# A change to a kernel

A Trainium2 kernel in raw Bass. Each change is traced through the code before it is run; then its result is given, and at the end why.

## The inputs

The reference program's inputs, by name, type and shape:

~~~text
x: float32 [4, 256, 256]
ctx_512: float32 [4, 256, 64]
L0_attn_w_q: float32 [128, 256]
L0_attn_w_k: float32 [128, 256]
L0_attn_w_v: float32 [128, 256]
L0_attn_w_o: float32 [256, 128]
L0_attn_gate: float32 [1]
L0_attn_M: float32 [128, 128]
L0_attn_z: float32 [128]
L0_xattn_W_k: float32 [64, 64]
L0_xattn_b_k: float32 [64]
L0_xattn_ln_gamma: float32 [256]
L0_xattn_ln_beta: float32 [256]
L0_ffn_weight: float32 [256, 256]
L1_attn_Wq: float32 [256, 1024]
L1_attn_Wk: float32 [256, 1024]
L1_attn_Wv: float32 [256, 2048]
L1_attn_Wg: float32 [256, 2048]
L1_attn_Ws: float32 [256, 1024]
L1_attn_Wo: float32 [2048, 256]
L1_attn_g_norm_weight: float32 [128]
L1_xattn_Wq: float32 [2048, 256]
L1_xattn_w_kc_q: float32 [16, 128, 192]
L1_xattn_w_kc_kv: float32 [16, 128, 64]
L1_xattn_W_qr: float32 [16, 192, 64]
L1_xattn_W_kr: float32 [16, 64, 64]
L1_xattn_Wo: float32 [256, 2048]
L1_ffn_wa: float32 [256, 16]
L1_ffn_rg: float32 [16, 256, 128]
L1_ffn_rgb: float32 [16, 128]
L1_ffn_rw1: float32 [16, 256, 128]
L1_ffn_rb1: float32 [16, 128]
L1_ffn_rw2: float32 [16, 128, 256]
L1_ffn_rb2: float32 [16, 256]
L1_ffn_sg: float32 [2, 256, 128]
L1_ffn_sgb: float32 [2, 128]
L1_ffn_sw1: float32 [2, 256, 128]
L1_ffn_sb1: float32 [2, 128]
L1_ffn_sw2: float32 [2, 128, 256]
L1_ffn_sb2: float32 [2, 256]
~~~

## The kernel

This version passes the check below. Parts that the changes do not touch are left out, as marked.

~~~python
from contextlib import ExitStack
import numpy as np
import concourse.bass as bass
from concourse import mybir
F32 = mybir.dt.float32
F32R = mybir.dt.float32r
BF16 = mybir.dt.bfloat16
ALU = mybir.AluOpType
ACT = mybir.ActivationFunctionType
AX = mybir.AxisListType
ds = bass.ds
P = 128
# ... lines 13 to 39 left out
    def before(self, name, i=0):
        bank, count, per = self.at[name]
        return count if per is None else i * per[bank] + count
    def after(self, name, i=0):
# ... lines 44 to 57 left out
    def step(self, ins):
        ins.then_inc(self.sem, 1)
        self.n += 1
        self.last = (self.sem, self.now())
    def mark(self, ins, sem, value):
        ins.then_inc(sem, 1)
        self.last = (sem, value)
# ... lines 65 to 74 left out
def decoder_kernel(nc, t, out):
    B, S, D = t["x"].shape
    NT = B * S // P
    TB = S // P
    NTOK = B * S
    C = D // P
    HALF = 512
# ... lines 82 to 111 left out
    D_BODY = (["q0", "q1", "k0", "k1", "em0", "em1", "v0", "v1", "cu0", "cu1",
# ... lines 113 to 122 left out
    E_BODY = ["sc00", "sc01", "sc10", "sc11", "pt00", "pt01", "sc20", "sc21", "cx0", "pt10", "pt11", "sc30", "sc31",
              "cx1", "pt20", "pt21", "q0", "cx2", "pt30", "pt31", "q1", "cx3"]
    E_BODY = ["e." + n for n in E_BODY]
    banks.loop(E_BODY, PAIRS, not_in_last=("e.q0", "e.q1"))
# ... lines 127 to 134 left out
    with ExitStack() as ctx:
# ... lines 136 to 140 left out
        X = sb("X", [P, NT, D])
# ... lines 142 to 195 left out
        amin = carve(4, HALF)
# ... lines 197 to 259 left out
        F_COLS = 2 * C * P
        assert 2 * F_COLS + C * (2 * DC + E) <= O_AT
        T_AT = 2 * F_COLS
        TS = split_view(T_AT, C, 2 * DC)
        WR = split_view(T_AT + C * 2 * DC, C, E)
        at[0] = 0
        CT = carve(PAIRS, NTOK)
        QE = carve(NTOK)
        PX = carve(2, 2, TB, S)
        PXT = carve(2, 2, TB, S)
        nmx = carve(NT, 2)
# ... lines 271 to 286 left out
        comb_dram = nc.dram_tensor("comb_by_expert", [NE, NTOK], F32, kind="Internal").ap()
# ... lines 288 to 345 left out
        emax_ready = sem("emax_ready")
# ... lines 347 to 354 left out
        def _(sp):
            xv = t["x"].rearrange("b (h p) d -> p (b h) d", p=P)
            for half in range(2):
                tt = slice(half * NT // 2, (half + 1) * NT // 2)
                sp.dma_start(X[:, tt, :], xv[:, tt, :]).then_inc(loaded_x[half], 16)
# ... lines 360 to 464 left out
            for b in range(B):
                tt = slice(b * TB, (b + 1) * TB)
                sp.wait_ge(x_final, b + 1)
                sp.dma_start(ov[:, tt, :], X[:, tt, :]).then_inc(stored, 16)
            sp.wait_ge(stored, 16 * B)
        @block.tensor
        def _(pe):
# ... lines 472 to 475 left out
            def full(ins, name):
                ins.then_inc(filled[banks.bank(name)], 1)
            def evac(name, i=0):
                pe.wait_ge(evacuated[banks.bank(name)], banks.after(name, i))
# ... lines 480 to 514 left out
            for n, q in enumerate("qk"):
                for half in range(2):
                    name = f"a{q}{half}"
                    pb = fill(name)
                    for c in range(C):
                        last = pe.matmul(pb, WT[:, 2 * n + c, :], HT[:, c, half * HALF:(half + 1) * HALF],
# ... lines 521 to 535 left out
            for half in range(2):
                name = f"kvT{half}"
                pb = fill(name)
                full(pe.matmul(pb[0:DC, :], wkT, ctxT[:, half * HALF:(half + 1) * HALF], start=True, stop=True), name)
# ... lines 540 to 645 left out
            def project_half_T(name, w, half, i=0):
                pb = fill(f"{name}{half}", i)
                for c in range(C):
                    last = product(pb, [v[:, c, :] for v in w], [h[:, c, half * HALF:(half + 1) * HALF] for h in (HTH, HTL)],
# ... lines 650 to 654 left out
            def slot_attention_trip(i, last_trip=False):
# ... lines 656 to 734 left out
                def slots_T(g):
                    pb = fill(f"d.pt{g}", i)
# ... lines 737 to 739 left out
                    full(last, f"d.pt{g}")
# ... lines 741 to 765 left out
                for name, next_in_bank in (("q0", "cu0"), ("q1", "cu1"), ("k0", "g0"), ("k1", "g1"), ("v0", "wot"), ("v1", "at0")):
# ... lines 767 to 775 left out
                for g in range(2):
# ... lines 777 to 780 left out
                    evac(f"d.pt{g}", i)
# ... lines 782 to 785 left out
                    else:
# ... lines 787 to 792 left out
                        if not last_trip:
# ... lines 794 to 806 left out
            slot_attention_trip(PAIRS - 1, last_trip=True)
# ... lines 808 to 810 left out
            def context_attention_trip(i, last_trip=False):
                def e_scores(b, h):
                    name = f"e.sc{b}{h}"
# ... lines 814 to 817 left out
                    for n in range(TB):
                        last = pe.matmul(pb[:, n * S:(n + 1) * S], QE[rows, tile(b * TB + n)], krT[rows, b * S:(b + 1) * S],
                                         start=True, stop=True)
                    full(last, name)
                def e_probs_T(b, h):
                    name = f"e.pt{b}{h}"
# ... lines 824 to 830 left out
                def e_context(b):
                    name = f"e.cx{b}"
                    pb = fill(name, i)
                    evac(f"e.pt{b}0", i)
                    evac(f"e.pt{b}1", i)
                    for h in range(2):
                        for c in range(TB):
                            last = pe.matmul(pb[h * DC:(h + 1) * DC, 0:S], kr[:, b * TB + c, 0, :], PXT[:, b % 2, h, c, :],
                                             start=(c == 0), stop=(c == TB - 1))
                    full(last, name)
                e_step = {"sc": e_scores, "pt": e_probs_T, "cx": e_context}
                for name in E_BODY:
                    if name[2:3] == "q":
                        if not last_trip:
# ... lines 845 to 847 left out
                    elif name[2:4] in e_step:
# ... lines 849 to 860 left out
            context_attention_trip(PAIRS - 1, last_trip=True)
# ... lines 862 to 902 left out
            def experts_trip(i, first_trip=False):
                for e in range(2):
                    pe.wait_ge(lo_ready[f"f{e}"], i + 1)
                    for x in range(2):
                        for half in range(2):
                            name = f"f.{'gu'[x]}{half}{e}"
                            pb = fill(name, i)
                            for c in range(C):
                                last = product(pb, [w[:, e, x, c, :] for w in FGU],
                                               [h[:, c, half * HALF:(half + 1) * HALF] for h in (HTH, HTL)],
# ... lines 913 to 929 left out
        def _(act):
            own = Steps(act, act_steps)
            def full(name, i=0):
                act.wait_ge(filled[banks.bank(name)], banks.after(name, i))
                return ps[:, banks.bank(name), :]
            def evac(ins, name, i=0):
                own.mark(ins, evacuated[banks.bank(name)], banks.after(name, i))
            roots, norms = [0], [0]
            def inverse_root(batches=range(B)):
# ... lines 939 to 943 left out
                own.mark(act.activation(guess[:, tt], nt[:, tt], ACT.Exp, scale=-0.5), guess_ready, roots[0])
            def normalize_odd(k, batches=range(B)):
                norms[0] += 1
                act.wait_ge(nmr_ready, norms[0])
                for b in batches:
                    n = 2 * b + 1
                    own.mark(act.activation(HN[:, n, :], X[:, n, :], ACT.Identity, bias=nmr[:, n:n + 1],
                                              scale=rstd[:, n:n + 1]), h_odd, k * B + b + 1)
# ... lines 952 to 962 left out
            own.mark(act.activation(gg[:, 0:1], gg[:, 0:1], ACT.Exp, scale=-1.0), gate_ready, 1)
            for half, name in enumerate(("w0", "w1")):
                evac(act.copy(WT[:, half * 4:half * 4 + 4, :].rearrange("p a b -> p (a b)"), full(name)), name)
            for half, name in enumerate(("ctx0", "ctx1")):
                evac(act.copy(ctxT[0:DC, half * HALF:(half + 1) * HALF], full(name)[0:DC, :]), name)
# ... lines 968 to 975 left out
            for half in range(2):
                evac(act.copy(kvT[:, half * HALF:(half + 1) * HALF], full(f"kvT{half}")[0:DC, :]), f"kvT{half}")
# ... lines 978 to 981 left out
            for half in range(2):
                evac(act.copy(krT[:, half * HALF:(half + 1) * HALF], full(f"kr{half}")), f"kr{half}")
# ... lines 984 to 996 left out
            for g, group in enumerate(GROUPS):
                act.wait_ge(simnorm_ready, g + 1)
                for b in group:
                    pb = full(f"bs{b}")
                    for n in range(TB):
                        k = b * TB + n
                        ins = act.activation(SIM[:, k, :], pb[:, n * S:(n + 1) * S], ACT.Identity,
                                             bias=nmr[:, k:k + 1], scale=rstd[:, k:k + 1])
# ... lines 1005 to 1034 left out
            def exp_s(name, i, trip):
                for g in range(2):
                    act.wait_ge(evacuated[banks.bank(f"{name}{g}")], banks.after(f"{name}{g}", i))
                    et = ET[:, g * HALF:(g + 1) * HALF]
                    own.mark(act.activation(et, et, ACT.Exp), em_exp, trip * 2 + (g + 1))
            def slot_attention_trip(i, last_trip=False):
                for half in range(2):
                    evac(act.copy(qT[:, half * HALF:(half + 1) * HALF], full(f"d.q{half}", i)), f"d.q{half}", i)
# ... lines 1043 to 1050 left out
                for g in range(2):
                    rc = RC[:, 4 * g:4 * g + 4, :].rearrange("p a b -> p (a b)")
                    own.mark(act.activation(rc, rc, ACT.Exp, scale=-1.0), rc_ready, i * 2 + (g + 1))
# ... lines 1054 to 1057 left out
                if not last_trip:
# ... lines 1059 to 1064 left out
                def exp_slots(g):
                    act.wait_ge(ok_shifted, i * 2 + (g + 1))
                    pm = PM[:, 4 * g:4 * g + 4, :]
                    own.mark(act.activation(pm, pm, ACT.Exp, scale=M ** -0.5), ok_exp, i * 2 + (g + 1))
                def root_mean_squares(b):
# ... lines 1070 to 1081 left out
                    own.mark(act.activation(rmsl[:, sl], rmsl[:, sl], ACT.Exp, scale=-0.5), rms_guess, i * B + (b + 1))
# ... lines 1083 to 1090 left out
                evac(act.copy(PT[:, 0:HALF], full("d.pt0", i)), "d.pt0", i)
                exp_slots(1)
                root_mean_squares(0)
                evac(act.copy(PT[:, HALF:], full("d.pt1", i)), "d.pt1", i)
# ... lines 1095 to 1101 left out
                if not last_trip:
# ... lines 1103 to 1113 left out
                if not last_trip:
# ... lines 1115 to 1122 left out
            slot_attention_trip(PAIRS - 1, last_trip=True)
# ... lines 1124 to 1131 left out
            split_t = lambda i: Tall[:, ds(i, 1), :, :].rearrange("p i c n -> p (i c n)")
            split_hi("t", T_AT, Tall[:, 0].rearrange("p c n -> p (c n)"), 1)
            split_ht_hi(4)
            evac(act.copy(QE[:, 0:HALF], full("first_q0")), "first_q0")
            def context_attention_trip(i, last_trip=False):
                def e_exp(b, h):
                    pb = full(f"e.sc{b}{h}", i)
                    act.wait_ge(emax_ready, i * 8 + (2 * b + h + 1))
                    for n in range(TB):
                        k = b * TB + n
                        ins = act.activation(PX[:, b % 2, h, n, :], pb[:, n * S:(n + 1) * S], ACT.Exp, bias=nmx[:, k, h:h + 1],
                                             accum_out=esum[:, k, h:h + 1])
                        if n == TB - 1:
                            evac(ins, f"e.sc{b}{h}", i)
                        else:
                            own.step(ins)
                for name in E_BODY:
                    kind, at_ = name[2:4], name[4:]
                    if kind == "sc":
                        e_exp(int(at_[0]), int(at_[1]))
                    elif kind == "pt" and at_[1] == "0":
                        b = int(at_[0])
                        evac(act.copy(PXT[:, b % 2, 0, :, :].rearrange("p a b -> p (a b)"), full(name, i)), name, i)
                    elif kind == "cx":
                        b = int(at_)
                        dst = CT[:, ds(i, 1), b * S:(b + 1) * S].rearrange("p i s -> p (i s)")
                        evac(act.copy(dst, full(name, i)[:, 0:S]), name, i)
                    elif kind == "q0" and not last_trip:
                        evac(act.copy(QE[:, 0:HALF], full(name, i)), name, i)
                    if name == "e.sc11" and not last_trip:
                        split_hi("t", T_AT, split_t(i + 1), i + 2)
# ... lines 1163 to 1166 left out
            context_attention_trip(PAIRS - 1, last_trip=True)
# ... lines 1168 to 1171 left out
            split_hi("r", T_AT + C * 2 * DC, flat(wr), 1)
            normalize(5)
            evac(act.activation(AFF.rearrange("p a b -> p (a b)"), full("lg")[:, 0:NT * E], ACT.Sigmoid), "lg")
            def experts_trip(i, last_trip=False):
                def split_yc_hi(e):
                    for half in range(2):
                        sl = slice(half * HALF, (half + 1) * HALF)
                        act.wait_ge(yc_ready, i * 4 + (2 * e + half + 1))
                        own.mark(act.copy(OH[:, e, sl], YC[:, e, sl]), yc_hi, i * 4 + (2 * e + half + 1))
                def split_in_hi(e):
                    if not last_trip:
# ... lines 1183 to 1185 left out
                for e in range(2):
                    act.wait_ge(loaded_fb[e], i * 32 + 32)
                    for half in range(2):
                        name = f"f.g{half}{e}"
                        evac(act.activation(Y[:, e, half * HALF:(half + 1) * HALF], full(name, i), ACT.Gelu,
# ... lines 1191 to 1201 left out
            experts_trip(F_TRIPS - 1, last_trip=True)
# ... lines 1203 to 1208 left out
        def _(dve):
            own = Steps(dve, dve_steps)
            def full(name, i=0):
                dve.wait_ge(filled[banks.bank(name)], banks.after(name, i))
                return ps[:, banks.bank(name), :]
            def evac(ins, name, i=0):
                own.mark(ins, evacuated[banks.bank(name)], banks.after(name, i))
# ... lines 1216 to 1231 left out
            def layer_norm(k, batches=range(B)):
                norms[0] += 1
                tt = slice(batches[0] * TB, (batches[-1] + 1) * TB)
                for n in range(tt.start, tt.stop):
                    own.step(dve.bn_stats(st6[:, n, :], X[:, n, :]))
# ... lines 1237 to 1243 left out
                for b in batches:
                    n = 2 * b
                    own.mark(dve.tensor_scalar(HN[:, n, :], X[:, n, :], rstd[:, n:n + 1], nmr[:, n:n + 1],
# ... lines 1247 to 1277 left out
            for n in range(4):
                name = f"a{'qk'[n // 2]}{n % 2}"
                dve.wait_ge(aexp_ready, n + 1)
                dst = (SQ, SK)[n // 2][:, (n % 2) * HALF:(n % 2 + 1) * HALF]
# ... lines 1282 to 1284 left out
            own.mark(dve.tensor_reduce(col[:, 0:1], wf, AX.XY, ALU.add, apply_absolute_value=True), wabs_ready, 1)
# ... lines 1286 to 1325 left out
            def add_to_x(name, b, i=0):
                xb = X[:, b * TB:(b + 1) * TB, :].rearrange("p n d -> p (n d)")
                evac(dve.tensor_tensor(xb, full(name, i), xb, ALU.add), name, i)
            for name in A_ORDER:
# ... lines 1330 to 1332 left out
                elif name[:2] == "ml" and n % TB == TB - 1:
                    gated_outputs(n // TB)
                elif name[:2] == "ax":
# ... lines 1336 to 1350 left out
            for b in range(B):
# ... lines 1352 to 1359 left out
                own.mark(dve.tensor_reduce(col[:, NT + b * TB:NT + (b + 1) * TB], SIM[:, sl, :], AX.X, ALU.max,
                                             negate=True), simmax_ready, b + 1)
            def add_attended(b):
# ... lines 1363 to 1366 left out
                for n in range(b * TB, (b + 1) * TB):
                    own.step(dve.scalar_tensor_tensor(out=X[:, n, :], in0=SIM[:, n, :],
                                                      scalar=col[:, 2 * NT + n:2 * NT + n + 1], in1=X[:, n, :],
                                                      op0=ALU.mult, op1=ALU.add))
            def quantize(g):
# ... lines 1372 to 1377 left out
                own.step(dve.tensor_reduce(amax, HN[:, tt, :], AX.X, ALU.max, apply_absolute_value=True))
# ... lines 1379 to 1400 left out
            def add_fed(group):
                for b in group:
                    for n in range(b * TB, (b + 1) * TB):
                        ins = dve.scalar_tensor_tensor(out=X[:, n, :],
                                                       in0=full(f"cy{b}")[:, (n % TB) * D:(n % TB + 1) * D],
                                                       scalar=col[:, 4 * NT + n:4 * NT + n + 1], in1=X[:, n, :],
# ... lines 1407 to 1417 left out
            def split_lo(name, at_col, raw, count):
                cols = slice(at_col, at_col + raw.shape[-1])
                dve.wait_ge(hi_ready[name], count)
                own.mark(dve.tensor_tensor(WL[:, cols], raw, WH32[:, cols], ALU.subtract), lo_ready[name], count)
# ... lines 1422 to 1429 left out
            split_lo("sv", SV_AT, flat(wsv[:]), 1)
            split_ht_lo(3)
            split_lo("qk", QK_AT, flat(wqk[:]), 1)
            split_lo("g", G_AT, flat(wg[:]), 1)
            def clip_s(name, i=0):
                for g in range(2):
                    evac(dve.tensor_scalar(ET[:, g * HALF:(g + 1) * HALF], full(f"{name}{g}", i), 32.0, -32.0,
                                           ALU.min, ALU.max), f"{name}{g}", i)
            def slot_attention_trip(i, last_trip=False):
                for half in range(2):
                    evac(dve.tensor_copy(kT[:, half * HALF:(half + 1) * HALF], full(f"d.k{half}", i)), f"d.k{half}", i)
# ... lines 1441 to 1446 left out
                def softmax_in(g):
# ... lines 1448 to 1455 left out
                    own.step(dve.tensor_reduce(mx, heads, AX.X, ALU.max))
# ... lines 1457 to 1464 left out
                def softmax_sums(g):
                    s8 = slice(8 * g, 8 * g + 8)
                    heads = PM[:, 4 * g:4 * g + 4, :].rearrange("p n (h m) -> p (n h) m", h=2)
                    own.step(dve.tensor_reduce(slotsum[:, s8], heads, AX.X, ALU.add))
# ... lines 1469 to 1489 left out
                    for j in range(4):
                        n, h = b * TB + j // 2, j % 2
                        hv = slice(h * DV, (h + 1) * DV)
                        ins = dve.scalar_tensor_tensor(out=SG[:, n, hv], in0=pb[:, j * DV:(j + 1) * DV],
                                                       scalar=coef[:, b * 4 + j:b * 4 + j + 1], in1=SG[:, n, hv],
                                                       op0=ALU.mult, op1=ALU.mult)
                        if j == 3:
                            evac(ins, f"d.o{b}", i)
                        else:
                            own.step(ins)
                for j in range(4):
                    mask("at", ATd, j)
                softmax_in(0)
                for j in range(4, 6):
                    mask("at", ATd, j)
                softmax_out(0)
                for j in range(6, 8):
                    mask("at", ATd, j)
                softmax_sums(0)
                softmax_in(1)
                for j in range(2):
                    mask("bt", BTd, j)
                softmax_out(1)
                for j in range(2, 4):
                    mask("bt", BTd, j)
                softmax_sums(1)
                gate_outputs(0)
                gate_outputs(1)
                for j in range(4, 8):
                    mask("bt", BTd, j)
                split_outputs_lo(0)
                split_outputs_lo(1)
                if not last_trip:
                    split_lo("sv", SV_AT, flat(wsv[:]), i + 2)
                    split_lo("qk", QK_AT, flat(wqk[:]), i + 2)
                split_lo("o", O_AT, flat(wo[:]), i + 1)
                gate_outputs(2)
                gate_outputs(3)
                if not last_trip:
                    clip_s("d.s", i)
                for b in range(2, B):
                    split_outputs_lo(b)
                if not last_trip:
                    split_lo("g", G_AT, flat(wg[:]), i + 2)
                for batches in ((0, 1), (2, 3)):
                    for b in batches:
                        add_to_x(f"d.dx{b}", b, i)
                    if last_trip:
                        own.settle()
                        layer_norm(4, batches)
            clip_s("first_s")
            dve.wait_ge(loaded_gnorm, 16)
            with dve.Fori(0, PAIRS - 1) as i:
                own.enter(i, 2 * (1 + 3) + 4 * (2 + 3))
                slot_attention_trip(i)
                own.leave(PAIRS - 1)
            slot_attention_trip(PAIRS - 1, last_trip=True)
            def add_and_normalize(step, k):
                for batches in ((0, 1), (2,), (3,)):
                    for b in batches:
                        add_to_x(f"{step}{b}", b)
                    own.settle()
                    layer_norm(k, batches)
                    split_ht_lo(k, batches)
            split_t = lambda i: Tall[:, ds(i, 1), :, :].rearrange("p i c n -> p (i c n)")
            split_lo("t", T_AT, Tall[:, 0].rearrange("p c n -> p (c n)"), 1)
            split_ht_lo(4)
            own.mark(dve.tensor_copy(col[:, 0:1], col[:, 1:2]), x_after_d, 1)
            evac(dve.tensor_copy(QE[:, HALF:], full("first_q1")), "first_q1")
            def context_attention_trip(i, last_trip=False):
                def scale(b, h):
                    name = f"e.sc{b}{h}"
                    dve.wait_ge(evacuated[banks.bank(name)], banks.after(name, i))
                    es = esum[:, b * TB:(b + 1) * TB, h]
                    own.step(dve.reciprocal(es, es))
                    own.settle()
                    for n in range(TB):
                        px = PX[:, b % 2, h, n, :]
                        ins = dve.tensor_scalar(px, px, esum[:, b * TB + n, h:h + 1], None, ALU.mult)
                        if n == 0:
# ... lines 1570 to 1591 stand in the diff
                own.leave(PAIRS - 1)
            context_attention_trip(PAIRS - 1, last_trip=True)
            for e in range(2):
                split_lo(f"f{e}", e * F_COLS, fgu[:, e].rearrange("p x c f -> p (x c f)"), 1)
            split_lo("r", T_AT + C * 2 * DC, flat(wr), 1)
            add_and_normalize("ex", 5)
            dve.wait_ge(loaded_router, 16 * 4)
            dve.wait_ge(evacuated[banks.bank("lg")], banks.after("lg"))
            revb = rev.unsqueeze(1).to_broadcast([P, NT, E])
            bcast = lambda v: v.unsqueeze(2).to_broadcast([P, NT, E])
            src = AFF
            for k in range(2):
                best, first = tk[:, 2 * k, :], tk[:, 2 * k + 1, :]
                pick = TK[:, k, :, :]
                own.step(dve.tensor_reduce(best, src, AX.X, ALU.max))
                own.settle()
                own.step(dve.tensor_tensor(pick, src, bcast(best), ALU.is_equal))
                own.settle()
                own.step(dve.tensor_tensor(pick, pick, revb, ALU.mult))
                own.settle()
                own.step(dve.tensor_reduce(first, pick, AX.X, ALU.max))
                own.settle()
                own.step(dve.tensor_tensor(pick, pick, bcast(first), ALU.is_equal))
                own.settle()
                if k == 0:
                    own.step(dve.scalar_tensor_tensor(out=TK[:, 2, :, :], in0=pick, scalar=-4.0, in1=AFF, op0=ALU.mult,
                                                      op1=ALU.add))
                    own.settle()
                    src = TK[:, 2, :, :]
            own.step(dve.tensor_tensor(tk[:, 4, :], tk[:, 0, :], tk[:, 2, :], ALU.add))
            own.settle()
            own.step(dve.reciprocal(tk[:, 4, :], tk[:, 4, :]))
            own.settle()
            for k in range(2):
                own.step(dve.tensor_tensor(tk[:, 2 * k, :], tk[:, 2 * k, :], tk[:, 4, :], ALU.mult))
            own.settle()
            for k in range(2):
                own.step(dve.tensor_tensor(TK[:, k, :, :], TK[:, k, :, :], bcast(tk[:, 2 * k, :]), ALU.mult))
            own.step(dve.memset(CB[:, :, E:NE], 1.0))
            own.settle()
            own.mark(dve.tensor_tensor(CB[:, :, 0:E], TK[:, 0, :, :], TK[:, 1, :, :], ALU.add), shares_ready, 1)
            evac(dve.tensor_copy(CBT[:, 0:HALF], full("cb0")[0:NE, :]), "cb0")
            evac(dve.tensor_copy(CBT[:, HALF:], full("cb1")[0:NE, :]), "cb1")
            own.settle()
            own.mark(dve.tensor_copy(col[:, 0:1], col[:, 1:2]), comb_ready, 1)
            own.step(dve.tensor_tensor(X[:], X[:], HN[:], ALU.add))
            def experts_trip(i, last_trip=False):
                def split_yc_lo(e):
                    for half in range(2):
                        sl = slice(half * HALF, (half + 1) * HALF)
                        count = i * 4 + (2 * e + half + 1)
                        dve.wait_ge(yc_hi, count)
                        own.mark(dve.tensor_tensor(OL[:, e, sl], YC[:, e, sl], OH32[:, e, sl], ALU.subtract), yc_lo, count)
                for e in range(2):
                    dve.wait_ge(loaded_fb[e], i * 32 + 32)
                    for half in range(2):
                        sl = slice(half * HALF, (half + 1) * HALF)
                        g_name, name = f"f.g{half}{e}", f"f.u{half}{e}"
                        dve.wait_ge(evacuated[banks.bank(g_name)], banks.after(g_name, i))
                        evac(dve.scalar_tensor_tensor(out=YC[:, e, sl], in0=full(name, i), scalar=fub[:, e], in1=Y[:, e, sl],
                                                      op0=ALU.add, op1=ALU.mult), name, i)
                        if half == 0:
                            dve.wait_ge(loaded_bc[e], i * 16 + 16)
                        own.settle()
                        own.mark(dve.tensor_tensor(YC[:, e, sl], YC[:, e, sl], BC[:, e, sl], ALU.mult), yc_ready,
                                   i * 4 + (2 * e + half + 1))
                    if e == 0:
                        for o in range(2):
                            split_lo(f"fo{o}", O_AT + o * D, fo[:, o, :], i + 1)
                    split_yc_lo(e)
                if not last_trip:
                    for e in range(2):
                        split_lo(f"f{e}", e * F_COLS, fgu[:, e].rearrange("p x c f -> p (x c f)"), i + 2)
            with dve.Fori(0, F_TRIPS - 1) as i:
                experts_trip(i)
            experts_trip(F_TRIPS - 1, last_trip=True)
            dve.wait_ge(experts_out, F_TRIPS)
            for b in range(B):
                xb = X[:, b * TB:(b + 1) * TB, :].rearrange("p n d -> p (n d)")
                own.mark(dve.tensor_tensor(xb, ps[:, banks.bank(f"acc{b}"), :], xb, ALU.add), x_final, b + 1)
# ... lines 1672 to 1685 left out
def kernel(**inputs):
# ... lines 1687 to 1693 left out
    aps = {n: nc.dram_tensor(f"in_{n}", a.shape, _mybir.dt.from_np(a.dtype), kind="ExternalInput").ap()
           for n, a in arrays.items()}
    shape = arrays["x"].shape
    out = nc.dram_tensor("out_x", shape, _mybir.dt.float32, kind="ExternalOutput").ap()
# ... lines 1698 to 1700 left out
~~~

## The check

Each version is built for the chip and then run in the instruction-level simulator with its race detector on. The run must end, and the outputs must be finite and agree with the reference within bounds. A version can fail by a data race, a semaphore race, a deadlock, NaN or inf, wrong values, a read of memory that it has not written, or a refusal by the build. The simulator fills memory that was never written with NaN and refuses most reads of bytes that still belong to an earlier tile.

## Change 1, to the kernel above

~~~diff
--- before.py
+++ after.py
@@ -1570,22 +1570,21 @@
                             own.step(ins)
                         else:
                             own.mark(ins, px_scaled, i * 8 + (2 * b + h + 1))
-                for name in E_BODY:
-                    kind, at_ = name[2:4], name[4:]
-                    b = int(at_[0]) if at_ else None
-                    if kind == "sc":
-                        h = int(at_[1])
-                        own.mark(dve.tensor_reduce(nmx[:, b * TB:(b + 1) * TB, h], full(name, i).rearrange("p (n s) -> p n s", n=TB),
-                                                     AX.X, ALU.max, negate=True), emax_ready, i * 8 + (2 * b + h + 1))
-                        if h == 1:
-                            scale(b, 0)
-                            scale(b, 1)
-                    elif kind == "pt" and at_[1] == "1":
-                        evac(dve.tensor_copy(PXT[:, b % 2, 1, :, :].rearrange("p a b -> p (a b)"), full(name, i)), name, i)
-                    elif kind == "q1" and not last_trip:
-                        evac(dve.tensor_copy(QE[:, HALF:], full(name, i)), name, i)
-                    if name == "e.sc20" and not last_trip:
-                        split_lo("t", T_AT, split_t(i + 1), i + 2)
+                def negated_max(b, h):
+                    name = f"e.sc{b}{h}"
+                    own.mark(dve.tensor_reduce(nmx[:, b * TB:(b + 1) * TB, h], full(name, i).rearrange("p (n s) -> p n s", n=TB),
+                                               AX.X, ALU.max, negate=True), emax_ready, i * 8 + (2 * b + h + 1))
+                def probs_T(b, h):
+                    name = f"e.pt{b}{h}"
+                    evac(dve.tensor_copy(PXT[:, b % 2, h, :, :].rearrange("p a b -> p (a b)"), full(name, i)), name, i)
+                for step, b, h in ((negated_max, 0, 0), (negated_max, 0, 1), (scale, 0, 0), (negated_max, 1, 0), (scale, 0, 1),
+                                   (negated_max, 1, 1), (scale, 1, 0), (probs_T, 0, 1), (scale, 1, 1), (negated_max, 2, 0),
+                                   (negated_max, 2, 1), (scale, 2, 0), (probs_T, 1, 1), (scale, 2, 1), (negated_max, 3, 0),
+                                   (negated_max, 3, 1), (scale, 3, 0), (probs_T, 2, 1), (scale, 3, 1), (probs_T, 3, 1)):
+                    step(b, h)
+                if not last_trip:
+                    split_lo("t", T_AT, split_t(i + 1), i + 2)
+                    evac(dve.tensor_copy(QE[:, HALF:], full("e.q1", i)), "e.q1", i)
             with dve.Fori(0, PAIRS - 1) as i:
                 own.enter(i, 8 * 2)
                 context_attention_trip(i)
~~~

### Trace

1. The diff, in order.
 - The `for name in E_BODY` walk on the vector queue is replaced by two helpers and an explicit list of 20 steps.
 - `negated_max(b, h)` reads the score bank `e.sc{b}{h}`, writes `nmx[:, b*TB:(b+1)*TB, h]` and marks `emax_ready`.
 - `probs_T(b, h)` copies bank `e.pt{b}{h}` to `PXT[:, b % 2, h]` and marks that bank's `evacuated`.
 - `scale` keeps its body, but its calls are interleaved with maxima and copies.
 - `split_lo("t", ..., i + 2)`, which writes `WL` columns from `T_AT` and marks `lo_ready["t"]`, moves from just after `e.sc20` to after the last `probs_T`.
 - The `QE[:, HALF:]` copy from `e.q1` stays last.

2. Are all the old operations still present, once each? The list has `negated_max` for (0,0) to (3,1), 8 entries; `scale` for the same 8 pairs; and `probs_T` for (0,1), (1,1), (2,1), (3,1). That is 20. The old walk had 8 maxima, 8 scales and 4 copies of the `pt` banks with `at_[1] == "1"`. Operands are the same expressions, with h = 1 in each `probs_T` call. The maxima and the copies remain vector reads of PSUM with SBUF outputs, each with one PSUM tensor input. Nothing new is illegal here.

3. Do the counters still rise in the order of their values? `emax_ready` gets `i * 8 + (2 * b + h + 1)`: the maxima run 00, 01, 10, 11, 20, 21, 30, 31, hence 1 to 8 in trip 0. `px_scaled` uses the same formula, and the scales also run 00 to 31, hence 1 to 8. A middle trip i = 1 gives 9 to 16 for both. The copies run 01, 11, 21, 31, the order in which the tensor queue has those names. These counts are consistent.

4. Does the step counter still match `own.enter(i, 8 * 2)`? With TB = 2, as the eight-chunk layout used by `quantize` and the `HALF = 512` bank view suggest, each `scale` makes one `own.step` for the reciprocal and one for n = 0; n = 1 is a mark. Eight scales give 16 steps. The number is unchanged because only order changed.

5. Does interleaving break `own.settle()` inside `scale`? The reciprocal of `es` is followed at once by `own.settle()`, with no other operation between them, so the settle concerns that reciprocal. The Trainium skill's VectorE page warns that a same-engine read-after-write through a scalar operand is not made safe by the drain; the settle is still in its place. `negated_max` writes `nmx`, which `scale` does not touch.

6. Could the exponentials overwrite `PX` too early? `e_exp(2, 0)` writes `PX[:, 0, 0]` after `emax_ready >= 5`. In the new list `negated_max(2, 0)` follows `probs_T(0, 1)`, which waits for `filled` of `e.pt01`. The tensor queue fills `pt00` before `pt01`, and the TensorE page says matmuls complete in program order, so both transposes of batch 0 have read `PX`. Likewise `negated_max(3, 0)` is behind `probs_T(1, 1)`. That hazard closes.

7. Could `PXT` be overwritten before `e_context` reads it? `probs_T(2, 1)` writes `PXT[:, 0, 1]` after `filled` of `pt21`, which comes after `cx0` in `E_BODY`. `probs_T(3, 1)` writes `PXT[:, 1, 1]` after `pt31`, which comes after `cx1`. The earlier readers have completed in both cases.

8. Do the moved maxima and copies make the queues wait in a circle? Following the tensor order `sc00 sc01 sc10 sc11 pt00 pt01 sc20 sc21 cx0 pt10 pt11 sc30 sc31 cx1 pt20 pt21 q0 cx2 pt30 pt31 q1 cx3`:
 - `probs_T(0, 1)` needs `pt01`, whose scaled input is count 2, from `scale(0, 1)`, earlier.
 - `scale(1, 1)` waits for the scalar engine's evacuation of `sc11`, which `e_exp(1, 1)` makes before its own `pt00` copy.
 - `probs_T(1, 1)` needs `pt11`, whose input is count 4, from `scale(1, 1)`, earlier.
 - `probs_T(2, 1)` needs `pt21`, whose input is count 6, from `scale(2, 1)`, earlier.
 On the printed producer and consumer lines these agree up to `pt21`.

9. What does `q0` need, and where does that now come from? In trip i, `E_BODY` puts `e.q0` on the tensor queue after `pt21` and before `cx2 pt30 pt31`. For a trip other than the last, the scalar engine copies it by `evac(act.copy(QE[:, 0:HALF], full(name, i)), name, i)`, giving the next trip's `QE`. Its weights are pair i + 1's, held in the split view `TS = split_view(T_AT, C, 2 * DC)`. `project_half_T` builds the product from `[v[:, c, :] for v in w]` and `(HTH, HTL)`, so it takes the split pieces of the weight, the low part among them. That low part for pair i + 1 is written only by `split_lo("t", T_AT, split_t(i + 1), i + 2)`.

10. Before the change that split stood right after the `sc20` maximum, well ahead of `q0`. Now it stands after `probs_T(3, 1)`. Trip 0 by hand: `scale(3, 0)`, `probs_T(2, 1)` and `scale(3, 1)` can run. The vector queue then reaches `probs_T(3, 1)` and waits on `filled` of `e.pt31`. On the tensor queue `pt31` is behind `pt30`, `cx2` and `q0`. `q0` needs `lo_ready["t"] >= 2`, but `split_lo` is still behind `probs_T(3, 1)` and only `split_lo("t", ..., Tall[:, 0], 1)` has run, so the count is 1.

11. Does some other writer break that circle? The scalar engine's `split_hi("t", ..., i + 2)` after `e.sc11` marks `hi_ready`, not `lo_ready`, and does not write the low columns of `WL`. No other printed line marks `lo_ready["t"]` to 2. The circle is `probs_T(3, 1)` → `pt31` → `q0` → `split_lo` → `probs_T(3, 1)`.

12. The three lines of the tensor queue's `q` branch are left out, so the wait itself is not printed. The experts' branch shows the pattern: `pe.wait_ge(lo_ready[f"f{e}"], i + 1)` stands before the first product with those pieces. If the wait were absent at `q0`, the product of `q1`, which follows `pt31`, would read `WL` unordered against the moved split, which would be a data race; `q0` takes the new low part, so an ordering of the split before `q0` is needed and a wait is the likely form.

13. Does the last copy add anything? `e.q1` comes after `pt31` on the tensor queue and the `QE[:, HALF:]` copy comes after the split, so this position is harmless by itself. The last trip skips both operations, but the loop's first trip would already stop.

14. The counters, `PX`, `PXT` and the interleaving hold. The fault is the moved low split: the tensor queue wants it at `q0`, while the vector queue places it behind a transpose that follows `q0`. This occurs on every schedule of the first trip, so the forecast is a deadlock; a data race on `WL` is the remote alternative.

Verdict before the run: it deadlocks (chance of passing: 4 in 100).

### Result

The version deadlocked.

~~~text
DeadlockException: Deadlock detected!
simulate(): machine quiescent with 7 timeline(s) still parked — deadlock:
  Core 0: DVE waits for PE, PE waits for DVE.
  The program has branches, so an instruction said to be still to come may never run.
  Core 0: DVE is stuck at I-4122 (TensorCopy, kernel.py:1579): filled3 (Sem103) is 76 and must be >= 77. PE I-1600 (Matmult, kernel.py:819) adds 1 on each pass of its loop, and PE is stuck in that loop at I-1692; 6 more instructions would add to it.
  Core 0: PE is stuck at I-1692 (RegisterAlu, just before kernel.py:634): lo_ready_t (Sem172) is 1 and must be >= 2. DVE I-4126 (TensorTensor, kernel.py:1421) would add 1, but comes 3 instructions after I-4122, where DVE is stuck.
  Core 0: SP is stuck at I-170 (DMACopy, kernel.py:446): comb_ready (Sem196) is 0 and must be >= 1. DVE I-4333 (TensorCopy, kernel.py:1635) would add 1, but comes 115 instructions after I-4122, where DVE is stuck.
  Core 0: PL is stuck at I-4471 (EventSemaphore, just after kernel.py:1207): barrier_Pool_Activation_PE_DVE_SP_gather (Sem96) is 0 and must be >= 4. SP I-4468 (Drain, just after kernel.py:468) would add 1, but comes 59 instructions after I-170, where SP is stuck; 3 more instructions would add to it.
  Core 0: ACT is stuck at I-2903 (TensorCopy, kernel.py:1160): filled0 (Sem100) is 68 and must be >= 69. PE I-1587 (Matmult, kernel.py:819) adds 1 on each pass of its loop, and PE is stuck in that loop at I-1692; 6 more instructions would add to it.
~~~

## Trying a fix

Steps 10 and 11 found it. DVE's I-4122 is `probs_T(3, 1)`, with `filled3` 76 against 77. PE has `lo_ready_t` 1 against 2; I-4126, the moved `split_lo`, stands three instructions behind I-4122. A repair must split before any copy that PE produces after `q0`.

~~~diff
--- before.py
+++ after.py
@@ -1583,6 +1583,7 @@
                                    (negated_max, 3, 1), (scale, 3, 0), (probs_T, 2, 1), (scale, 3, 1), (probs_T, 3, 1)):
                     step(b, h)
+                    if step is negated_max and (b, h) == (2, 0) and not last_trip:
+                        split_lo("t", T_AT, split_t(i + 1), i + 2)
                 if not last_trip:
-                    split_lo("t", T_AT, split_t(i + 1), i + 2)
                     evac(dve.tensor_copy(QE[:, HALF:], full("e.q1", i)), "e.q1", i)
             with dve.Fori(0, PAIRS - 1) as i:
~~~

The split again follows the `sc20` maximum, ahead of `q0`. ACT's `split_hi` follows `e_exp(1, 1)`, whose maximum is already marked, so no new circle arises. The previous trip's `q1` was awaited before its `QE` copy, so `WL` is free. `split_lo` uses a mark and leaves the 16 steps intact. The interleaved list stays; the run already reached `probs_T(3, 1)`. What remains is a race in later trips that the deadlock hid, which looks unlikely. Chance of passing: 94 in 100.

The patched version passed the check.

The patched version passed, which bears out the cause; it was not run on a chip. The patch cures the fault: `q0` has its low split before the vector queue waits on `pt31`. It gives up only the split's place at the end of the list; the interleaving stays. By `E_BODY`, a place after `scale(3, 1)` would also precede that wait. That `WL` was free rested on left-out `q` lines.

## Why change 1 failed

The rule, from the code: a queue must not wait for the consumer of what it produces later, nor for work behind that consumer on the consumer's in-order queue. Before the change, the split stood right after the `e.sc20` maximum, and the vector queue had by then waited for nothing behind `q0`. The Trainium skill's PSUM page says VectorE's queue is strict FIFO and matmuls complete in program order, so a chip would hang too (not run).

The trace in hindsight. The forecast was right. Steps 9 and 10 decided it, and they hold. Step 12 rested on the left-out `q` branch and guessed its wait; the message confirms a wait on `lo_ready_t` at 2, so the race alternative is settled. Step 8's inputs to the `pt` fills and step 11's remark on what `split_hi` writes rested on left-out lines. The patched version's pass agrees with step 14, which found no fault but the moved split.

To carry over. When a producing step is moved later on one in-order queue, list the consumers' place on the other queue and check that no wait now ahead of the producer depends on that consumer or on work issued after it.
